# A change to a kernel

A Trainium2 kernel in raw Bass. Each change is traced through the code before it is run; then its result is given, and at the end why.

## The inputs

From the reference program:

~~~python
kernel_name = 'mk_adj_preln_d2_adj_r2_3a23d5'
_drawn_inputs = setup_inputs
def setup_inputs(seed: int=0):
    np.random.seed(seed)
    _w = jnp.asarray
    def _rec_inputs():
        import jax
        import jax.numpy as jnp
        _gk = jax.random.key(seed)
        x = -0.000929 + 1 * jax.random.normal(jax.random.fold_in(_gk, 1), (4096, 128), jnp.float32)
        _a = jax.random.bernoulli(jax.random.fold_in(_gk, 2), 0.00390625, (4096, 4096))
        _a = jnp.logical_or(_a, jnp.eye(4096, dtype=bool))
        _af = _a.astype(jnp.float32)
        adj = _af
        return (x, adj)
    x, adj = _rec_inputs()
    def _L0_gnn_setup():
        import jax, jax.numpy as jnp
        import numpy as np
        N, DIN, DOUT = (4096, 128, 128)
        NEG = -9000000000000000.0
        ALPHA = 0.2
        key = jax.random.key(seed)
        kx, ka, kw, ks, kr = jax.random.split(key, 5)
        X = jax.random.normal(kx, (N, DIN), dtype=jnp.float32)
        A = (jax.random.uniform(ka, (N, N)) < 0.01).astype(jnp.float32)
        A = A.at[jnp.arange(N), jnp.arange(N)].set(1.0)
        lim_w = float(np.sqrt(6.0 / (DIN + DOUT)))
        W = jax.random.uniform(kw, (DOUT, DIN), jnp.float32, -lim_w, lim_w)
        b = jnp.zeros((DOUT,), jnp.float32)
        lim_a = float(np.sqrt(6.0 / (DOUT + 1)))
        a_s = jax.random.uniform(ks, (DOUT, 1), jnp.float32, -lim_a, lim_a)
        a_r = jax.random.uniform(kr, (DOUT, 1), jnp.float32, -lim_a, lim_a)
        return {'X': X, 'A': A, 'W': W, 'b': b, 'a_s': a_s, 'a_r': a_r}
    _L0_gnn_all = _L0_gnn_setup()
    _L0_gnn_in = {k: v for k, v in _L0_gnn_all.items() if k in ('W', 'b', 'a_s', 'a_r')}
    del _L0_gnn_all
    def _L1_gnn_setup():
        import jax, jax.numpy as jnp
        import numpy as np
        N, D = (4096, 128)
        EDGE_PROB = 0.005
        COS_EPS = 1e-08
        key = jax.random.key(seed)
        kx, ka = jax.random.split(key)
        x = jax.random.normal(kx, (N, D), dtype=jnp.float32)
        adj = (jax.random.uniform(ka, (N, N)) < EDGE_PROB).astype(jnp.float32)
        return {'t': jnp.float32(0.0), 'x': x, 'adj': adj, 'alpha': jnp.float32(0.5), 'beta': jnp.float32(1.0)}
    _L1_gnn_all = _L1_gnn_setup()
    _L1_gnn_in = {k: v for k, v in _L1_gnn_all.items() if k in ('t', 'alpha', 'beta')}
    del _L1_gnn_all
    return {'x': x, 'adj': adj, 'L0_gnn_W': _L0_gnn_in['W'], 'L0_gnn_b': _L0_gnn_in['b'], 'L0_gnn_a_s': _L0_gnn_in['a_s'], 'L0_gnn_a_r': _L0_gnn_in['a_r'], 'L1_gnn_t': _L1_gnn_in['t'], 'L1_gnn_alpha': _L1_gnn_in['alpha'], 'L1_gnn_beta': _L1_gnn_in['beta']}
def setup_inputs(seed=0):
    import zlib
    import numpy as np
    out = dict(_drawn_inputs(seed))
    spreads = {'L0_gnn_b': (0.0, 0.1)}
    factors = {}
    for name, (base, spread) in spreads.items():
        noise = np.random.default_rng([zlib.crc32(name.encode()), seed]).standard_normal(out[name].shape)
        drawn = base * np.exp(spread * noise) if base else spread * noise
        out[name] = jnp.asarray(drawn.astype(out[name].dtype))
    for name, factor in factors.items():
        out[name] = (out[name] * factor).astype(out[name].dtype)
    return out
~~~

## The kernel

This version passes the check below.

~~~python
from contextlib import ExitStack
import concourse.bass as bass
from concourse import mybir
ALU = mybir.AluOpType
ACT = mybir.ActivationFunctionType
F32 = mybir.dt.float32
F16 = mybir.dt.float16
BF16 = mybir.dt.bfloat16
U8 = mybir.dt.uint8
U16 = mybir.dt.uint16
AX = mybir.AxisListType
P = 128
SLOPE = 0.2
LN_EPS = 1e-5
COS_EPS = 1e-8
HN_SCALE = 256.0
DH_SCALE = 1024.0
H_SCALE = 64.0
EDGE = 4.0
Y_SCALE = 16.0
def gat_then_cosine_diffusion(nc, x, adjT, WT, params, out):
    N, D = x.shape
    T = N // P
    CW = 1024
    C = N // CW
    R = CW // P
    HW = CW // 2
    RH = R // 2
    A = D + 1
    BK = 3
    NT = C * T
    SLOTS = 4
    ASLOTS = 4
    TP = T // 2
    assert D == P and N == C * CW
    assert T * EDGE < 256
    def bank(r):
        return r // BK, (r % BK) * A
    BANKS = [(k, min(BK, R - BK * k)) for k in range((R + BK - 1) // BK)]
    def wait(engine, semaphore, value):
        if not (isinstance(value, int) and value <= 0):
            engine.wait_ge(semaphore, value)
    with ExitStack() as ctx:
        def sb(name, shape, dt=F32):
            return ctx.enter_context(nc.sbuf_tensor(name, shape, dt))
        def sem(name):
            return ctx.enter_context(nc.semaphore(name))
        adj8 = sb("adj8", [P, NT, CW], U8)
        stage = sb("stage", [P, SLOTS, CW])
        cbuf = sb("cbuf", [P, T * A])
        gbuf = sb("gbuf", [P, T, A])
        res = sb("res", [P, T, D])
        wt = sb("wt", [P, 2, CW])
        degs = sb("degs", [P, 2, HW], U16)
        degb = sb("degb", [P, CW], BF16)
        ident = sb("ident", [P, P])
        ones = sb("ones", [1, P])
        ones16 = sb("ones16", [P, P], F16)
        onesb = sb("onesb", [P, 2], BF16)
        hcol = sb("hcol", [P, R], F16)
        bst = sb("bst", [P, R, 6])
        mv = sb("mv", [P, 2, R, 2])
        pow_in = sb("pow_in", [P, 3, T])
        rstd = sb("rstd", [P, T])
        dis = sb("dis", [P, T])
        invn = sb("invn", [P, T])
        half = sb("half", [P, T])
        nmr = sb("nmr", [P, T])
        ssq = sb("ssq", [P, T])
        disd = sb("disd", [P, T])
        vj = sb("vj", [P, T])
        gj = sb("gj", [P, T])
        rden = sb("rden", [P, R])
        sc = sb("sc", [P, 16])
        (C_RMAX, C_RTOP, C_M8R, C_M2R, C_MBS, C_BAS, C_EMA, C_SIG, C_MSIG,
         C_BSC, C_NB, C_E0, C_AS, C_T) = range(14)
        def col(k):
            return sc[:, k:k + 1]
        def row(ap, t):
            return ap[:, bass.ds(t, 1), :].squeeze(1)
        def flat(ap):
            return ap.rearrange("p a b -> p (a b)")
        SHIFT = 16
        cb = cbuf[:, SHIFT:SHIFT + N]
        h1 = cbuf[:, SHIFT:SHIFT + N].rearrange("p (t d) -> p t d", d=D)
        hp = cbuf[:, :].bitcast(F16)[:, 0:T * (2 * D + 1)].rearrange("p (t a) -> p t a", a=2 * D + 1)
        late = flat(adj8[:, NT - T:NT, :]).bitcast(F32)
        h0 = late[:, 0:T * D].rearrange("p (t d) -> p t d", d=D)
        h0T = late[:, T * D:2 * T * D]
        wk = flat(adj8[:, NT - T - 4:NT - T, :]).bitcast(F32)
        par_sb = wk[:, 0:4 * P + 4]
        w_sb, as_sb, bc_sb = wk[:, 0:P], wk[:, P:2 * P], wk[:, 2 * P:3 * P]
        ar_as = wk[:, 3 * P:3 * P + 2]
        alpha, beta = wk[:, 3 * P + 2:3 * P + 3], wk[:, 3 * P + 3:3 * P + 4]
        brow = wk[:, 3 * P + 4:4 * P + 5]
        wtr = wk[:, 4 * P + 8:4 * P + 8 + A]
        ws_sb = wk[:, 6 * P:7 * P]
        adj_pairs = flat(adj8[:, :, :]).bitcast(U16).rearrange("p (n i) -> p n i", i=HW)
        dh = flat(stage[:, :, :]).bitcast(F16).rearrange("p (t k d) -> p t k d", k=2, d=D)
        yp = flat(stage[:, 0:2, :]).bitcast(F16).rearrange("p (b k i) -> p b k i", b=2, k=2)
        fin = flat(stage[:, 2:4, :])[:, 0:R * A].rearrange("p (r a) -> p r a", a=A)
        hnT = flat(gbuf[:, :, :])[:, 0:N].bitcast(F16).rearrange("p (k i) -> p k i", k=2)
        hn = flat(degs[:, :, :]).bitcast(F32).rearrange("p (t d) -> p t d", d=D)
        tot = degb[:, :].bitcast(F32)[:, 0:A]
        a16 = wt[:, 0, :].bitcast(BF16).rearrange("p (s i) -> p s i", s=ASLOTS)
        hparts = wt[:, 1, :].bitcast(F16).rearrange("p (k t d) -> p k t d", k=2, d=D)
        ps = ctx.enter_context(nc.psum_tensor("ps", [P, 8, 512], F32))
        def area(k):
            return flat(ps[:, 2 * k:2 * k + 2, :])
        def first_bank(c):
            return 4 * (c % 2)
        def acc(fb, r, width):
            b, o = bank(r)
            return ps[:, fb + b, o:o + width]
        def accs(fb, k, n):
            return ps[:, fb + k, 0:n * A].rearrange("p (r a) -> p r a", a=A)
        x_loaded = [sem(f"x_loaded{q}") for q in range(C)]
        w_loaded = sem("w_loaded")
        stage_loaded = [sem(f"stage_loaded{s}") for s in range(SLOTS)]
        adj_kept = sem("adj_kept")
        consts_ready = sem("consts_ready")
        pow_asked = sem("pow_asked")
        pow_done = sem("pow_done")
        dve_step = sem("dve_step")
        wprod_ready = sem("wprod_ready")
        wprod_kept = sem("wprod_kept")
        nmr_ready = sem("nmr_ready")
        h0_ready = [sem(f"h0_ready{q}") for q in range(C)]
        h0T_psum = sem("h0T_psum")
        h0T_ready = sem("h0T_ready")
        H_psum = sem("H_psum")
        H_kept = sem("H_kept")
        s_psum = sem("s_psum")
        rmax_part = sem("rmax_part")
        rmax_row = sem("rmax_row")
        rmax_one = sem("rmax_one")
        rmax_all = sem("rmax_all")
        shift_ready = sem("shift_ready")
        vg_ready = sem("vg_ready")
        c_raw = sem("c_raw")
        scal_ready = sem("scal_ready")
        g_ready = sem("g_ready")
        c_ready = sem("c_ready")
        p_ready = sem("p_ready")
        p_used = sem("p_used")
        count_step = sem("count_step")
        degb_ready = sem("degb_ready")
        deg_psum = sem("deg_psum")
        acc_free = sem("acc_free")
        h1_ready = sem("h1_ready")
        ssq_ready = sem("ssq_ready")
        dh_hi = sem("dh_hi")
        dh_lo = sem("dh_lo")
        a16_dve = sem("a16_dve")
        a16_act = sem("a16_act")
        a16_used = sem("a16_used")
        d_free = [sem(f"d_free{k}") for k in range(2)]
        d_step = sem("d_step")
        hn_ready = sem("hn_ready")
        hnT_psum = sem("hnT_psum")
        hnT_hi = sem("hnT_hi")
        hnT_lo = sem("hnT_lo")
        hp_hi = sem("hp_hi")
        hp_ready = sem("hp_ready")
        tot_psum = sem("tot_psum")
        z_ready = sem("z_ready")
        q_ready = sem("q_ready")
        y_ready = sem("y_ready")
        yhi_ready = sem("yhi_ready")
        ylo_ready = sem("ylo_ready")
        y_used = sem("y_used")
        fin_step = sem("fin_step")
        out_ready = sem("out_ready")
        stored = sem("stored")
        xt = x.rearrange("(t p) d -> p t d", p=P)
        ot = out.rearrange("(t p) d -> p t d", p=P)
        at = adjT.rearrange("(t p) (c i) -> c t p i", p=P, i=CW)
        POW_LN0 = [q + 1 for q in range(C)]
        def POW_DIS(c):
            return C + 2 * c + 1
        def POW_LN1(c):
            return C + 2 * c + 2
        POW_NORM = 3 * C + 1
        block = ctx.enter_context(nc.Block())
        @block.sync
        def _(sp):
            sp.dma_start(par_sb, params).then_inc(w_loaded, 16)
            sp.dma_start(wtr[:, 0:D], WT).then_inc(w_loaded, 16)
            for q in range(C):
                sp.dma_start(res[:, q * R:(q + 1) * R, :], xt[:, q * R:(q + 1) * R, :]).then_inc(x_loaded[q], 16)
            def load(c, g, first):
                for s in range(SLOTS):
                    if not first:
                        sp.wait_ge(adj_kept, c * T + g * SLOTS + s - (SLOTS - 1))
                    sp.dma_start(stage[:, s, :], at[c, g * SLOTS + s]).then_inc(stage_loaded[s], 16)
            load(0, 0, True)
            with sp.Fori(1, T // SLOTS) as g:
                load(0, g, False)
            with sp.Fori(1, C) as c:
                with sp.Fori(0, T // SLOTS) as g:
                    load(c, g, False)
            for c in range(C):
                sp.wait_ge(out_ready, c + 1)
                sp.dma_start(ot[:, c * R:(c + 1) * R, :], res[:, c * R:(c + 1) * R, :]).then_inc(stored, 16)
            sp.wait_ge(stored, 16 * C)
        @block.gpsimd
        def _(pool):
            pool.memset(ident[:, :], 0.0).then_inc(consts_ready, 1)
            pool.memset(half[:, :], -0.5).then_inc(consts_ready, 1)
            pool.memset(ones[:, :], 1.0).then_inc(consts_ready, 1)
            pool.memset(ones16[:, :], 1.0).then_inc(consts_ready, 1)
            pool.memset(onesb[:, :], 1.0).then_inc(consts_ready, 1)
            pool.memset(hcol[:, :], H_SCALE).then_inc(consts_ready, 1)
            pool.wait_ge(consts_ready, 6)
            pool.affine_select(out=ident[:, :], in_=ident[:, :], compare_op=ALU.not_equal, fill=1.0, base=0,
                               pattern=[[-1, P]], channel_multiplier=1).then_inc(consts_ready, 1)
            chunk_cols = [slice(q * R, (q + 1) * R) for q in range(C)]
            asks = [(rstd, 0, w) for w in chunk_cols]
            for w in chunk_cols:
                asks += [(dis, 1, w), (rstd, 0, w)]
            asks.append((invn, 2, slice(0, T)))
            for k, (dst, src, w) in enumerate(asks):
                pool.wait_ge(pow_asked, k + 1)
                nc.gpsimd.tensor_tensor(dst[:, w], pow_in[:, src, w], half[:, w], ALU.pow).then_inc(pow_done, 1)
        @block.scalar
        def _(act):
            def normalize(dst, t):
                return nc.scalar.activation(dst, res[:, t, :], ACT.Relu, bias=nmr[:, t:t + 1], scale=rstd[:, t:t + 1])
            act.wait_ge(wprod_ready, 1)
            nc.scalar.activation(wtr[:, D:A], ps[:, 7, 128:129], ACT.Copy).then_inc(wprod_kept, 1)
            nc.scalar.activation(brow[:, D:A], ps[:, 7, 130:131], ACT.Copy).then_inc(wprod_kept, 1)
            nc.scalar.activation(col(C_BAS), ps[:, 7, 131:132], ACT.Copy).then_inc(wprod_kept, 1)
            nc.scalar.activation(ws_sb, ps[:, 7, 0:P], ACT.Copy).then_inc(wprod_kept, 1)
            nc.scalar.activation(col(C_EMA), alpha, ACT.Exp, scale=-1.0).then_inc(scal_ready, 1)
            for q in range(C):
                act.wait_ge(h0T_psum, q + 1)
                nc.scalar.activation(h0T[:, q * CW:(q + 1) * CW], area(q % 2), ACT.Copy).then_inc(h0T_ready, 1)
                if q % 2 == 0:
                    act.wait_ge(nmr_ready, q // 2 + 1)
                    for t in range(R):
                        ins = normalize(h0[:, (q + 1) * R + t, :], (q + 1) * R + t)
                    ins.then_inc(h0_ready[q + 1], 1)
            act.wait_ge(shift_ready, 1)
            nc.scalar.activation(gj[:, :], gbuf[:, :, D], ACT.Exp, bias=col(C_M2R), scale=SLOPE).then_inc(vg_ready, 1)
            nc.scalar.activation(vj[:, :], gbuf[:, :, D], ACT.Exp, bias=col(C_M8R), scale=1 - SLOPE).then_inc(vg_ready, 1)
            def c_exp(q):
                act.wait_ge(s_psum, q + 1)
                nc.scalar.activation(cb[:, q * CW:(q + 1) * CW], area(0 if q == 0 else 2), ACT.Exp, bias=col(C_MBS),
                                     scale=-(1 - SLOPE)).then_inc(c_raw, 1)
            def keep(g):
                for s in range(SLOTS):
                    act.wait_ge(stage_loaded[s], 16 * g + 16)
                    nc.scalar.activation(adj8[:, g * SLOTS + s, :], stage[:, s, :], ACT.Copy,
                                         scale=EDGE).then_inc(adj_kept, 1)
            GC = T // SLOTS
            c_exp(0)
            nc.scalar.activation(col(C_E0), col(C_NB), ACT.Exp).then_inc(scal_ready, 1)
            for q in range(1, C):
                keep(2 * q - 2)
                keep(2 * q - 1)
                c_exp(q)
            def norm1(c):
                act.wait_ge(nmr_ready, C // 2 + 1 + c)
                for t in range(c * R, (c + 1) * R):
                    ins = normalize(h1[:, t, :], t)
                ins.then_inc(h1_ready, 1)
            AHEAD = 5
            with act.Fori(2 * C - 2, GC + AHEAD) as g:
                keep(g)
            act.wait_ge(g_ready, C)
            act.wait_ge(c_ready, C)
            for c in range(C - 1):
                norm1(c)
                with act.Fori((c + 1) * GC + AHEAD, min((c + 2) * GC + AHEAD, C * GC)) as g:
                    keep(g)
            def dis_h(q):
                act.wait_ge(pow_done, POW_DIS(q))
                for t in range(q * R, (q + 1) * R):
                    ins = nc.scalar.activation(dh[:, t, 0, :], h1[:, t, :], ACT.Copy, scale=dis[:, t:t + 1])
                ins.then_inc(dh_hi, 1)
            def squares(q):
                act.wait_ge(h1_ready, q + 1)
                if q >= 1:
                    act.wait_ge(ssq_ready, q)
                for t in range(R):
                    ins = nc.scalar.activation(area(1)[:, t * D:(t + 1) * D], h1[:, q * R + t, :], ACT.Square,
                                               accum_out=ssq[:, q * R + t:q * R + t + 1])
                ins.then_inc(ssq_ready, 1)
            act.wait_ge(adj_kept, NT)
            for q in range(C - 1):
                dis_h(q)
            act.wait_ge(acc_free, C - 1)
            for q in range(C - 1):
                squares(q)
            def widen(c, hf, g):
                for s in range(ASLOTS // 2, ASLOTS):
                    k = (2 * c + hf) * T + g * ASLOTS + s
                    wait(act, a16_used, k - (ASLOTS - 1))
                    nc.scalar.activation(a16[:, s, :], adj8[:, c * T + g * ASLOTS + s, hf * HW:(hf + 1) * HW],
                                         ACT.Copy).then_inc(a16_act, 1)
            def make_hn(c, hf):
                for t in range(RH):
                    tile = c * R + hf * RH + t
                    ins = nc.scalar.activation(hn[:, t, :], row(h1, tile), ACT.Copy, scale=invn[:, bass.ds(tile, 1)])
                ins.then_inc(hn_ready, 1)
            def hnT_high(sub, hf):
                act.wait_ge(hnT_psum, sub)
                w = bass.ds((sub - 1) * HW, HW)
                nc.scalar.activation(hnT[:, 0, w], ps[:, 4 + hf, :], ACT.Copy).then_inc(hnT_hi, 1)
            def beside_diffusion(c, hf):
                sub = 2 * c + hf
                first = isinstance(c, int) and sub == 0
                widen(c, hf, 0)
                if first:
                    widen(c, hf, 1)
                    norm1(C - 1)
                    act.wait_ge(h1_ready, C)
                    dis_h(C - 1)
                    squares(C - 1)
                else:
                    hnT_high(sub, 1 - hf)
                    widen(c, hf, 1)
                    make_hn(c, hf)
                if hf == 1:
                    nc.scalar.activation(hparts[:, 0, :, :], h1[:, bass.ds(c * R, R), :], ACT.Copy,
                                         scale=H_SCALE).then_inc(hp_hi, 1)
                for g in range(2, GC):
                    widen(c, hf, g)
                    if first and g == 5:
                        act.wait_ge(pow_done, POW_NORM)
                        act.wait_ge(degb_ready, C)
                        make_hn(c, hf)
            act.wait_ge(p_used, NT)
            beside_diffusion(0, 0)
            beside_diffusion(0, 1)
            with act.Fori(1, C) as c:
                beside_diffusion(c, 0)
                beside_diffusion(c, 1)
            hnT_high(2 * C, 1)
            def expo(n, par):
                act.wait_ge(z_ready, n + 1)
                nc.scalar.activation(area(par), area(par), ACT.Exp, bias=col(C_NB),
                                     scale=col(C_BSC)).then_inc(q_ready, 1)
            def y_high(n, par):
                act.wait_ge(y_ready, n + 1)
                wait(act, y_used, n - 1)
                nc.scalar.activation(yp[:, par, 0, :], wt[:, par, :], ACT.Copy,
                                     scale=Y_SCALE).then_inc(yhi_ready, 1)
            act.wait_ge(a16_used, 2 * NT)
            expo(0, 0)
            expo(1, 1)
            y_high(0, 0)
            expo(2, 0)
            y_high(1, 1)
            with act.Fori(1, NT // 2 - 1) as k:
                expo(2 * k + 1, 1)
                y_high(2 * k, 0)
                expo(2 * k + 2, 0)
                y_high(2 * k + 1, 1)
            expo(NT - 1, 1)
            y_high(NT - 2, 0)
            y_high(NT - 1, 1)
        @block.tensor
        def _(pe):
            pe.wait_ge(w_loaded, 16 * 2)
            pe.matmul(ps[:, 7, 0:P], w_sb, as_sb, start=True, stop=True)
            pe.matmul(ps[:, 7, 128:129], w_sb, ar_as[:, 0:1], start=True, stop=True)
            pe.matmul(ps[:, 7, 130:132], bc_sb, ar_as, start=True, stop=True).then_inc(wprod_ready, 1)
            pe.wait_ge(consts_ready, 7)
            def turn_h0(q):
                pe.wait_ge(h0_ready[q], 1)
                if q >= 2:
                    pe.wait_ge(h0T_ready, q - 1)
                for t in range(R):
                    mm = pe.transpose(area(q % 2)[:, t * P:(t + 1) * P], h0[:, q * R + t, :], ident[:, :])
                mm.then_inc(h0T_psum, 1)
            turn_h0(0)
            for q in range(C):
                if q + 1 < C:
                    turn_h0(q + 1)
                pe.wait_ge(h0T_ready, q + 1)
                if q == 0:
                    pe.wait_ge(wprod_kept, 4)
                if q >= 1:
                    pe.wait_ge(H_kept, q)
                for t in range(R):
                    mm = pe.matmul(acc(4, t, A), h0T[:, (q * R + t) * P:(q * R + t + 1) * P], wtr,
                                   start=True, stop=True)
                mm.then_inc(H_psum, 1)
            def scores(q):
                for f in range(CW // 512):
                    mm = pe.matmul(ps[:, (0 if q == 0 else 4) + f, :], ws_sb,
                                   h0T[:, q * CW + f * 512:q * CW + (f + 1) * 512], start=True, stop=True)
                mm.then_inc(s_psum, 1)
            scores(0)
            pe.wait_ge(rmax_part, 1)
            pe.transpose(ps[0:1, 7, 256:256 + P], col(C_RMAX), ident[:, :]).then_inc(rmax_row, 1)
            pe.wait_ge(rmax_one, 1)
            pe.matmul(ps[:, 7, 400:401], ones[:, :], sc[0:1, C_RTOP:C_RTOP + 1],
                      start=True, stop=True).then_inc(rmax_all, 1)
            def attend(c, k, first=False):
                fb = first_bank(c)
                for par in range(2):
                    n = c * T + 2 * k + par
                    pe.wait_ge(p_ready, n + 1)
                    for r in range(R):
                        mm = pe.matmul(acc(fb, r, A), wt[:, par, r * P:(r + 1) * P], gbuf[:, 2 * k + par, :],
                                       start=first and par == 0 and r % BK == 0, stop=False, skip_group_check=True)
                    mm.then_inc(p_used, 1)
            def degrees(c):
                pe.wait_ge(degb_ready, c + 1)
                for r in range(R):
                    mm = pe.matmul(ps[:, first_bank(c) + 3, r:r + 1], degb[:, r * P:(r + 1) * P], onesb[:, 0:1],
                                   start=r == 0, stop=r == R - 1, skip_group_check=True)
                mm.then_inc(deg_psum, 1)
            for c in range(C):
                if c >= 2:
                    pe.wait_ge(acc_free, c - 1)
                attend(c, 0, True)
                if c == 0:
                    for q in range(1, C):
                        if q >= 2:
                            pe.wait_ge(c_raw, q)
                        scores(q)
                        pe.wait_ge(g_ready, q + 1)
                        attend(c, q)
                    rest = C
                else:
                    attend(c, 1)
                    degrees(c - 1)
                    rest = 2
                with pe.Fori(rest // 2, TP // 2) as kk:
                    attend(c, 2 * kk)
                    attend(c, 2 * kk + 1)
            degrees(C - 1)
            def diffuse(c, hf, t):
                k = (2 * c + hf) * (T // 2) + (t // ASLOTS) * (ASLOTS // 2) + t % (ASLOTS // 2) + 1
                pe.wait_ge(a16_dve if t % ASLOTS < ASLOTS // 2 else a16_act, k)
                if t % R == 0:
                    pe.wait_ge(dh_lo, t // R + 1)
                for r in range(RH):
                    mm = pe.matmul(ps[:, 2 * hf + r // 2, (r % 2) * 2 * D:(r % 2 + 1) * 2 * D],
                                   a16[:, t % ASLOTS, r * P:(r + 1) * P], dh[:, t, :, :].rearrange("p k d -> p (k d)"),
                                   start=t == 0 and r % 2 == 0, stop=t == T - 1, skip_group_check=True)
                mm.then_inc(a16_used, 1)
            def diffuse_half(c, hf):
                pe.wait_ge(d_free[hf], c + 1)
                for t in range(T - ASLOTS):
                    diffuse(c, hf, t)
                pe.wait_ge(hn_ready, 2 * c + hf + 1)
                for t in range(RH):
                    mm = pe.transpose(ps[:, 4 + hf, t * P:(t + 1) * P], hn[:, t, :], ident[:, :])
                mm.then_inc(hnT_psum, 1)
                for t in range(T - ASLOTS, T):
                    diffuse(c, hf, t)
            with pe.Fori(0, C) as c:
                diffuse_half(c, 0)
                pe.wait_ge(ssq_ready, C)
                diffuse_half(c, 1)
            def cosine(c, t, n, par):
                wait(pe, y_ready, n - 1)
                if isinstance(n, int) and n < 2:
                    pe.wait_ge(d_free[par], C + 1)
                for a, b in ((0, 0), (0, 1), (1, 0)):
                    for f in range(CW // 512):
                        mm = pe.matmul(ps[:, 2 * par + f, :], hnT[:, a, bass.ds(t * P, P)],
                                       hnT[:, b, bass.ds(c * CW + f * 512, 512)],
                                       start=(a, b) == (0, 0), stop=a == 1, skip_group_check=True)
                mm.then_inc(z_ready, 1)
            def weigh(t, n, par, first=False):
                pe.wait_ge(ylo_ready, n + 1)
                for r in range(R):
                    hi, lo = (yp[:, par, k, r * P:(r + 1) * P] for k in range(2))
                    pe.matmul(acc(4, r, A), hi, hp[:, t, 0:A], start=first and r % BK == 0, stop=False,
                              skip_group_check=True)
                    pe.matmul(acc(4, r, D), hi, hp[:, t, A:A + D], start=False, stop=False, skip_group_check=True)
                    mm = pe.matmul(acc(4, r, A), lo, hp[:, t, 0:A], start=False, stop=False, skip_group_check=True)
                mm.then_inc(y_used, 1)
            cosine(0, 0, 0, 0)
            cosine(0, 1, 1, 1)
            pe.wait_ge(hnT_lo, 2 * C)
            pe.wait_ge(hp_ready, C)
            for t in range(T):
                pe.matmul(ps[:, 7, 0:A], ones16[:, :], hp[:, t, 0:A], start=(t == 0), stop=False, skip_group_check=True)
                mm = pe.matmul(ps[:, 7, 0:D], ones16[:, :], hp[:, t, A:A + D], start=False, stop=(t == T - 1),
                               skip_group_check=True)
            mm.then_inc(tot_psum, 1)
            cosine(0, 2, 2, 0)
            AHEAD = 3
            for c in range(C):
                for t in range(4):
                    n = c * T + t
                    cosine(c, t + AHEAD, n + AHEAD, (t + AHEAD) % 2)
                    if t == 0 and c >= 1:
                        pe.wait_ge(acc_free, C + c)
                    weigh(t, n, t % 2, t == 0)
                with pe.Fori(1, T // 4 - 1) as g:
                    for s in range(4):
                        cosine(c, 4 * g + s + AHEAD, c * T + 4 * g + s + AHEAD, (s + AHEAD) % 2)
                        weigh(4 * g + s, c * T + 4 * g + s, s % 2)
                for t in range(T - 4, T):
                    n = c * T + t
                    if t + AHEAD < T:
                        cosine(c, t + AHEAD, n + AHEAD, (t + AHEAD) % 2)
                    elif c + 1 < C:
                        cosine(c + 1, t + AHEAD - T, n + AHEAD, (t + AHEAD) % 2)
                    weigh(t, n, t % 2)
        @block.vector
        def _(dve):
            class Chain:
                def __init__(self, semaphore, base=0):
                    self.semaphore, self.base, self.k = semaphore, base, 0
                def link(self, ins):
                    self.k += 1
                    ins.then_inc(self.semaphore, 1)
                    dve.wait_ge(self.semaphore, self.base + self.k)
            pro = Chain(dve_step)
            def statistics(c, m=0):
                for t in range(R):
                    ins = nc.vector.bn_stats(bst[:, t, :], res[:, c * R + t, :])
                pro.link(ins)
                for t in range(R):
                    ins = nc.vector.bn_aggr(mv[:, m, t, :], bst[:, t, :])
                pro.link(ins)
                nc.vector.tensor_scalar(pow_in[:, 0, c * R:(c + 1) * R], mv[:, m, :, 1], LN_EPS, None,
                                        ALU.add).then_inc(pow_asked, 1)
            def mean_shift(c, answer, m=0):
                dve.wait_ge(pow_done, answer)
                w = slice(c * R, (c + 1) * R)
                nc.vector.scalar_tensor_tensor(out=nmr[:, w], in0=mv[:, m, :, 0], scalar=-1.0, in1=rstd[:, w],
                                               op0=ALU.mult, op1=ALU.mult).then_inc(nmr_ready, 1)
            def center(q, m):
                w = slice(q * R, (q + 1) * R)
                pro.link(nc.vector.tensor_tensor(h0[:, w, :], res[:, w, :],
                                                 mv[:, m, :, 0:1].broadcast_to([P, R, D]), ALU.subtract))
            def norm0(q):
                dve.wait_ge(pow_done, POW_LN0[q])
                w = slice(q * R, (q + 1) * R)
                nc.vector.scalar_tensor_tensor(
                    out=h0[:, w, :], in0=h0[:, w, :], scalar=0.0, in1=rstd[:, w].unsqueeze(2).broadcast_to([P, R, D]),
                    op0=ALU.max, op1=ALU.mult).then_inc(h0_ready[q], 1)
            def keep_H(q):
                dve.wait_ge(H_psum, q + 1)
                for k, n in BANKS:
                    t0 = q * R + k * BK
                    ins = nc.vector.tensor_tensor(gbuf[:, t0:t0 + n, :], accs(4, k, n),
                                                  brow.unsqueeze(1).broadcast_to([P, n, A]), ALU.add)
                ins.then_inc(H_kept, 1)
            dve.wait_ge(x_loaded[0], 16)
            statistics(0, 0)
            center(0, 0)
            norm0(0)
            dve.wait_ge(x_loaded[1], 16)
            statistics(1, 1)
            dve.wait_ge(x_loaded[2], 16)
            statistics(2, 0)
            mean_shift(1, POW_LN0[1], 1)
            center(2, 0)
            norm0(2)
            dve.wait_ge(x_loaded[3], 16)
            statistics(3, 1)
            dve.wait_ge(scal_ready, 1)
            pro.link(nc.vector.tensor_scalar(col(C_T), col(C_EMA), 1.0, None, ALU.add))
            pro.link(nc.vector.reciprocal(col(C_SIG), col(C_T)))
            nc.vector.tensor_scalar(col(C_MSIG), col(C_SIG), -1.0, -1.0, ALU.mult, ALU.add)
            nc.vector.tensor_scalar(col(C_BSC), beta, 1.0 / HN_SCALE ** 2, None, ALU.mult)
            nc.vector.scalar_tensor_tensor(out=col(C_NB), in0=beta, scalar=-1.0, in1=beta, op0=ALU.mult, op1=ALU.min)
            mean_shift(3, POW_LN0[3], 1)
            dve.wait_ge(wprod_kept, 4)
            pro.link(nc.vector.tensor_scalar(col(C_AS), col(C_BAS), -(1 - SLOPE), None, ALU.mult))
            for q in range(C):
                keep_H(q)
            dve.wait_ge(H_kept, C)
            nc.vector.tensor_reduce(col(C_RMAX), gbuf[:, :, D], AX.X, ALU.max).then_inc(rmax_part, 1)
            dve.wait_ge(rmax_row, 1)
            nc.vector.tensor_reduce(sc[0:1, C_RTOP:C_RTOP + 1], ps[0:1, 7, 256:256 + P], AX.X,
                                    ALU.max).then_inc(rmax_one, 1)
            dve.wait_ge(rmax_all, 1)
            nc.vector.tensor_scalar(col(C_M2R), ps[:, 7, 400:401], -SLOPE, None, ALU.mult)
            pro.link(nc.vector.tensor_scalar(col(C_M8R), ps[:, 7, 400:401], -(1 - SLOPE), None, ALU.mult))
            nc.vector.tensor_tensor(col(C_MBS), col(C_AS), col(C_M8R), ALU.add).then_inc(shift_ready, 1)
            def scale_H(q):
                w = slice(q * R, (q + 1) * R)
                nc.vector.tensor_tensor(gbuf[:, w, 0:D], gbuf[:, w, 0:D],
                                        gj[:, w].unsqueeze(2).broadcast_to([P, R, D]), ALU.mult)
                nc.vector.tensor_copy(gbuf[:, w, D], gj[:, w]).then_inc(g_ready, 1)
            def cap_c(q):
                dve.wait_ge(c_raw, q + 1)
                w = slice(q * CW, (q + 1) * CW)
                nc.vector.tensor_scalar(cb[:, w], cb[:, w], 1.0, None, ALU.min).then_inc(c_ready, 1)
            def edge_weights(c, t, par, first=False):
                n = c * T + t
                dve.wait_ge(adj_kept, n + 1)
                if not first:
                    dve.wait_ge(p_used, n - 1)
                nc.vector.scalar_tensor_tensor(out=wt[:, par, :], in0=cb[:, c * CW:(c + 1) * CW],
                                               scalar=vj[:, bass.ds(t, 1)], in1=adj8[:, n, :],
                                               op0=ALU.max, op1=ALU.mult).then_inc(p_ready, 1)
            def count_edges(c, k):
                m = c * TP + k
                if isinstance(k, int) and k == 0:
                    return
                if isinstance(k, int) and k == 1:
                    wait(dve, degb_ready, c)
                    before = adj_pairs[:, 2 * m - 2:2 * m, :]
                else:
                    dve.wait_ge(count_step, m - 1)
                    before = degs[:, :, :]
                nc.vector.tensor_tensor(degs[:, :, :], before, adj_pairs[:, bass.ds(2 * m, 2), :],
                                        ALU.add).then_inc(count_step, 1)
            def sum_counts(c):
                dve.wait_ge(count_step, (c + 1) * TP - 1)
                wait(dve, deg_psum, c)
                even, odd = (degs[:, k, :].bitcast(U8) for k in range(2))
                nc.vector.tensor_tensor(degb[:, :], even, odd, ALU.add).then_inc(degb_ready, 1)
                dve.sem_inc(count_step, 1)
            def edge_pair(c, k, first=False):
                edge_weights(c, 2 * k, 0, first)
                edge_weights(c, 2 * k + 1, 1, first)
                count_edges(c, k)
            def ask_dis(c):
                dve.wait_ge(deg_psum, c + 1)
                nc.vector.tensor_scalar(pow_in[:, 1, c * R:(c + 1) * R], ps[:, first_bank(c) + 3, 0:R], EDGE,
                                        1.0 / (EDGE * DH_SCALE ** 2), ALU.max, ALU.mult).then_inc(pow_asked, 1)
            def add_attention(c):
                fb = first_bank(c)
                dve.wait_ge(p_used, (c + 1) * T)
                for k, n in BANKS:
                    ins = nc.vector.reciprocal(rden[:, k * BK:k * BK + n], accs(fb, k, n)[:, :, D])
                pro.link(ins)
                for r in range(R):
                    dst = res[:, c * R + r, :]
                    ins = nc.vector.scalar_tensor_tensor(out=dst, in0=acc(fb, r, D), scalar=rden[:, r:r + 1],
                                                         in1=dst, op0=ALU.mult, op1=ALU.add)
                ins.then_inc(acc_free, 1)
            def x1_statistics(c):
                dve.wait_ge(acc_free, c + 1)
                statistics(c)
            dve.wait_ge(vg_ready, 2)
            scale_H(0)
            cap_c(0)
            dve.wait_ge(c_ready, 1)
            edge_weights(0, 0, 0, True)
            edge_weights(0, 1, 1, True)
            scale_H(1)
            scale_H(2)
            edge_pair(0, 1)
            cap_c(1)
            scale_H(3)
            edge_pair(0, 2)
            cap_c(2)
            edge_pair(0, 3)
            cap_c(3)
            with dve.Fori(2, TP // 2) as kk:
                edge_pair(0, 2 * kk)
                edge_pair(0, 2 * kk + 1)
            sum_counts(0)
            dve.wait_ge(c_ready, C)
            for c in range(1, C):
                edge_pair(c, 0)
                add_attention(c - 1)
                edge_pair(c, 1)
                edge_pair(c, 2)
                ask_dis(c - 1)
                x1_statistics(c - 1)
                edge_pair(c, 3)
                mean_shift(c - 1, POW_LN1(c - 1))
                with dve.Fori(2, TP // 2) as kk:
                    edge_pair(c, 2 * kk)
                    edge_pair(c, 2 * kk + 1)
                sum_counts(c)
            def dis_h_low(q):
                dve.wait_ge(dh_hi, q + 1)
                for t in range(q * R, (q + 1) * R):
                    ins = nc.vector.scalar_tensor_tensor(out=dh[:, t, 1, :], in0=h1[:, t, :], scalar=dis[:, t:t + 1],
                                                         in1=dh[:, t, 0, :], op0=ALU.mult, op1=ALU.subtract)
                ins.then_inc(dh_lo, 1)
            def widen(c, hf, g):
                for s in range(ASLOTS // 2):
                    k = (2 * c + hf) * T + g * ASLOTS + s
                    wait(dve, a16_used, k - (ASLOTS - 1))
                    nc.vector.tensor_copy(a16[:, s, :],
                                          adj8[:, c * T + g * ASLOTS + s, hf * HW:(hf + 1) * HW]).then_inc(a16_dve, 1)
            def take_diffusion(chain, c, hf, part):
                dve.wait_ge(a16_used, (2 * c + hf + 1) * T)
                for r in range(RH):
                    tile = c * R + hf * RH + r
                    o = (r % 2) * 2 * D + part * D
                    ins = nc.vector.scalar_tensor_tensor(
                        out=row(res, tile), in0=ps[:, 2 * hf + r // 2, o:o + D], scalar=disd[:, bass.ds(tile, 1)],
                        in1=row(res, tile), op0=ALU.mult, op1=ALU.add)
                if part:
                    chain.link(ins)
                else:
                    ins.then_inc(d_free[hf], 1)
            def hnT_low(sub, hf):
                dve.wait_ge(hnT_hi, sub)
                w = bass.ds((sub - 1) * HW, HW)
                nc.vector.tensor_tensor(hnT[:, 1, w], ps[:, 4 + hf, :], hnT[:, 0, w], ALU.subtract).then_inc(hnT_lo, 1)
            def drop_h1(chain, c):
                w = bass.ds(c * R, R)
                chain.link(nc.vector.scalar_tensor_tensor(out=res[:, w, :], in0=h1[:, w, :], scalar=col(C_MSIG),
                                                          in1=res[:, w, :], op0=ALU.mult, op1=ALU.add))
            def split_h1(chain, c):
                w = bass.ds(c * R, R)
                dve.wait_ge(hp_hi, c + 1)
                chain.link(nc.vector.scalar_tensor_tensor(out=hparts[:, 1, :, :], in0=h1[:, w, :], scalar=H_SCALE,
                                                          in1=hparts[:, 0, :, :], op0=ALU.mult, op1=ALU.subtract))
            def place_hp(c):
                w = bass.ds(c * R, R)
                nc.vector.tensor_copy(hp[:, w, D], hcol[:, :])
                nc.vector.tensor_copy(hp[:, w, 0:D], hparts[:, 0, :, :])
                nc.vector.tensor_copy(hp[:, w, A:A + D], hparts[:, 1, :, :]).then_inc(hp_ready, 1)
            def beside_diffusion(chain, c, hf):
                sub = 2 * c + hf
                for g in range(T // ASLOTS):
                    widen(c, hf, g)
                    if g == 1:
                        hnT_low(sub, 1 - hf)
                        take_diffusion(chain, c - 1 + hf, 1 - hf, 1)
                    if g == 2:
                        take_diffusion(chain, c - 1 + hf, 1 - hf, 0)
                    if g == 3 and hf == 0:
                        drop_h1(chain, c)
                    if g == 3 and hf == 1:
                        split_h1(chain, c)
                    if g == 4 and hf == 1:
                        place_hp(c)
            nc.vector.tensor_scalar(disd[:, 0:TP], dis[:, 0:TP], 1.0 / (EDGE * DH_SCALE ** 2), None,
                                    ALU.mult).then_inc(d_free[0], 1)
            dis_h_low(0)
            dve.wait_ge(p_used, NT)
            widen(0, 0, 0)
            add_attention(C - 1)
            ask_dis(C - 1)
            x1_statistics(C - 1)
            dis_h_low(1)
            mean_shift(C - 1, POW_LN1(C - 1))
            nc.vector.tensor_scalar(disd[:, TP:T], dis[:, TP:T], 1.0 / (EDGE * DH_SCALE ** 2), None,
                                    ALU.mult).then_inc(d_free[1], 1)
            widen(0, 0, 1)
            dis_h_low(2)
            widen(0, 0, 2)
            widen(0, 0, 3)
            drop_h1(pro, 0)
            widen(0, 0, 4)
            dve.wait_ge(ssq_ready, C)
            nc.vector.tensor_scalar(pow_in[:, 2, :], ssq[:, :], COS_EPS ** 2, 1.0 / HN_SCALE ** 2,
                                    ALU.max, ALU.mult).then_inc(pow_asked, 1)
            widen(0, 0, 5)
            dis_h_low(C - 1)
            widen(0, 0, 6)
            widen(0, 0, 7)
            beside_diffusion(pro, 0, 1)
            with dve.Fori(1, C) as c:
                chain = Chain(d_step, (c - 1) * 4)
                beside_diffusion(chain, c, 0)
                beside_diffusion(chain, c, 1)
            hnT_low(2 * C, 1)
            take_diffusion(pro, C - 1, 1, 1)
            take_diffusion(pro, C - 1, 1, 0)
            def mask(n, par):
                dve.wait_ge(q_ready, n + 1)
                wait(dve, ylo_ready, n - 1)
                nc.vector.scalar_tensor_tensor(out=wt[:, par, :], in0=area(par), scalar=col(C_E0),
                                               in1=adj8[:, n, :], op0=ALU.subtract, op1=ALU.mult).then_inc(y_ready, 1)
            def y_low(n, par):
                dve.wait_ge(yhi_ready, n + 1)
                nc.vector.scalar_tensor_tensor(out=yp[:, par, 1, :], in0=wt[:, par, :], scalar=Y_SCALE,
                                               in1=yp[:, par, 0, :], op0=ALU.mult,
                                               op1=ALU.subtract).then_inc(ylo_ready, 1)
            def take_sums(c):
                dve.wait_ge(y_used, (c + 1) * T)
                if c >= 1:
                    dve.wait_ge(out_ready, c)
                for k, n in BANKS:
                    ins = nc.vector.tensor_tensor(fin[:, k * BK:k * BK + n, :], accs(4, k, n),
                                                  tot[:, :].unsqueeze(1).broadcast_to([P, n, A]), ALU.add)
                ins.then_inc(acc_free, 1)
            def finish(c):
                dve.wait_ge(acc_free, C + 1 + c)
                pro.link(nc.vector.reciprocal(rden[:, :], fin[:, :, D]))
                pro.link(nc.vector.tensor_scalar(rden[:, :], rden[:, :], col(C_SIG), None, ALU.mult))
                for r in range(R):
                    dst = res[:, c * R + r, :]
                    ins = nc.vector.scalar_tensor_tensor(out=dst, in0=fin[:, r, 0:D], scalar=rden[:, r:r + 1],
                                                         in1=dst, op0=ALU.mult, op1=ALU.add)
                ins.then_inc(out_ready, 1)
            def mask_pair(k):
                mask(2 * k + 1, 1)
                y_low(2 * k, 0)
                mask(2 * k + 2, 0)
                y_low(2 * k + 1, 1)
            dve.wait_ge(scal_ready, 2)
            mask(0, 0)
            mask_pair(0)
            dve.wait_ge(tot_psum, 1)
            nc.vector.tensor_scalar(tot[:, :], ps[:, 7, 0:A], col(C_E0), EDGE * Y_SCALE, ALU.mult, ALU.mult)
            mask_pair(1)
            for c in range(C):
                if c >= 1:
                    mask_pair(c * TP)
                    mask_pair(c * TP + 1)
                with dve.Fori(c * TP + 2, c * TP + 4) as k:
                    mask_pair(k)
                if c >= 1:
                    finish(c - 1)
                with dve.Fori(c * TP + 4, (c + 1) * TP - (c == C - 1)) as k:
                    mask_pair(k)
                if c == C - 1:
                    mask(NT - 1, 1)
                    y_low(NT - 2, 0)
                    y_low(NT - 1, 1)
                take_sums(c)
            for hf in range(2):
                dve.wait_ge(d_free[hf], C + 1)
            finish(C - 1)
def kernel(**inputs):
    import numpy as _np
    import concourse.bacc as _bacc
    from concourse import mybir as _mybir
    from concourse.bass_utils import run_bass_kernel_spmd as _run
    x = _np.ascontiguousarray(inputs["x"])
    n = x.shape[1]
    b = _np.asarray(inputs["L0_gnn_b"])
    W = _np.asarray(inputs["L0_gnn_W"])
    a_s = _np.asarray(inputs["L0_gnn_a_s"])
    columns = [W, _np.broadcast_to(a_s, (n, n)), _np.broadcast_to(b[:, None], (n, n)),
               _np.asarray(inputs["L0_gnn_a_r"]), a_s,
               _np.broadcast_to(_np.asarray(inputs["L1_gnn_alpha"]), (n, 1)),
               _np.broadcast_to(_np.asarray(inputs["L1_gnn_beta"]), (n, 1)),
               _np.broadcast_to(b[None, :], (n, n))]
    arrays = {"x": x, "adjT": _np.asarray(inputs["adj"]).T, "WT": W.T, "params": _np.concatenate(columns, axis=1)}
    arrays = {k: _np.ascontiguousarray(v) for k, v in arrays.items()}
    nc = _bacc.Bacc("TRN2", target_bir_lowering=False, num_devices=1)
    args = [nc.dram_tensor(k, v.shape, _mybir.dt.from_np(v.dtype), kind="ExternalInput").ap()
            for k, v in arrays.items()]
    args.append(nc.dram_tensor("out", x.shape, _mybir.dt.from_np(x.dtype), kind="ExternalOutput").ap())
    gat_then_cosine_diffusion(nc, *args)
    r = _run(nc, [arrays], core_ids=[0])
    return r.results[0]["out"]
~~~

## The check

Each version is built for the chip and then run in the instruction-level simulator with its race detector on. The run must end, and the outputs must be finite and agree with the reference within bounds. A version can fail by a data race, a semaphore race, a deadlock, NaN or inf, wrong values, a read of memory that it has not written, or a refusal by the build. The simulator fills memory that was never written with NaN and refuses most reads of bytes that still belong to an earlier tile. The race detector takes semaphore waits and drains, with what follows from them, as order. Queue order serves between TensorE's matmuls and transposes, except in the row-tile case below; on another engine it does not order a compute instruction's write after an earlier compute instruction's read, whatever the distance. It also counts as data races, when nothing orders them, two engines on one PSUM bank and 32-partition quadrant, reads included; two matmuls from different row tiles of one tiling mode into one bank and quadrant; and two Pool instructions in which different Q7 cores both read or both write the same 16 partitions, the cores being counted from each operand's start partition. A wait on an engine's compute instruction covers its earlier compute instructions. Most reads of SBUF or PSUM bytes last written under another tensor's name are refused, padding included.

## Change 1, to the kernel above

~~~diff
--- before.py
+++ after.py
@@ -240,6 +240,12 @@
                     for t in range(R):
                         ins = normalize(h0[:, (q + 1) * R + t, :], (q + 1) * R + t)
                     ins.then_inc(h0_ready[q + 1], 1)
+            def keep(g):
+                for s in range(SLOTS):
+                    act.wait_ge(stage_loaded[s], 16 * g + 16)
+                    nc.scalar.activation(adj8[:, g * SLOTS + s, :], stage[:, s, :], ACT.Copy,
+                                         scale=EDGE).then_inc(adj_kept, 1)
+            keep(0)
             act.wait_ge(shift_ready, 1)
             nc.scalar.activation(gj[:, :], gbuf[:, :, D], ACT.Exp, bias=col(C_M2R), scale=SLOPE).then_inc(vg_ready, 1)
             nc.scalar.activation(vj[:, :], gbuf[:, :, D], ACT.Exp, bias=col(C_M8R), scale=1 - SLOPE).then_inc(vg_ready, 1)
@@ -247,17 +253,12 @@
                 act.wait_ge(s_psum, q + 1)
                 nc.scalar.activation(cb[:, q * CW:(q + 1) * CW], area(0 if q == 0 else 2), ACT.Exp, bias=col(C_MBS),
                                      scale=-(1 - SLOPE)).then_inc(c_raw, 1)
-            def keep(g):
-                for s in range(SLOTS):
-                    act.wait_ge(stage_loaded[s], 16 * g + 16)
-                    nc.scalar.activation(adj8[:, g * SLOTS + s, :], stage[:, s, :], ACT.Copy,
-                                         scale=EDGE).then_inc(adj_kept, 1)
             GC = T // SLOTS
             c_exp(0)
             nc.scalar.activation(col(C_E0), col(C_NB), ACT.Exp).then_inc(scal_ready, 1)
             for q in range(1, C):
-                keep(2 * q - 2)
-                keep(2 * q - 1)
+                with act.Fori((1, 2, 6)[q - 1], (2, 6, 9)[q - 1]) as g:
+                    keep(g)
                 c_exp(q)
             def norm1(c):
                 act.wait_ge(nmr_ready, C // 2 + 1 + c)
@@ -265,10 +266,9 @@
                     ins = normalize(h1[:, t, :], t)
                 ins.then_inc(h1_ready, 1)
             AHEAD = 5
-            with act.Fori(2 * C - 2, GC + AHEAD) as g:
+            with act.Fori(9, GC + AHEAD) as g:
                 keep(g)
             act.wait_ge(g_ready, C)
-            act.wait_ge(c_ready, C)
             for c in range(C - 1):
                 norm1(c)
                 with act.Fori((c + 1) * GC + AHEAD, min((c + 2) * GC + AHEAD, C * GC)) as g:
@@ -414,17 +414,23 @@
                                    start=r == 0, stop=r == R - 1, skip_group_check=True)
                 mm.then_inc(deg_psum, 1)
             for c in range(C):
+                if c == 1:
+                    pe.wait_ge(c_raw, C)
                 if c >= 2:
                     pe.wait_ge(acc_free, c - 1)
                 attend(c, 0, True)
                 if c == 0:
+                    scores(1)
                     for q in range(1, C):
-                        if q >= 2:
-                            pe.wait_ge(c_raw, q)
-                        scores(q)
                         pe.wait_ge(g_ready, q + 1)
                         attend(c, q)
-                    rest = C
+                    for q in range(2, C):
+                        with pe.Fori(2 * (q - 1), 2 * q) as kk:
+                            attend(c, 2 * kk)
+                            attend(c, 2 * kk + 1)
+                        pe.wait_ge(c_raw, q)
+                        scores(q)
+                    rest = 4 * (C - 1)
                 else:
                     attend(c, 1)
                     degrees(c - 1)
@@ -548,24 +554,24 @@
                 ins.then_inc(H_kept, 1)
             dve.wait_ge(x_loaded[0], 16)
             statistics(0, 0)
+            dve.wait_ge(x_loaded[1], 16)
+            statistics(1, 1)
             center(0, 0)
             norm0(0)
-            dve.wait_ge(x_loaded[1], 16)
-            statistics(1, 1)
+            mean_shift(1, POW_LN0[1], 1)
             dve.wait_ge(x_loaded[2], 16)
             statistics(2, 0)
-            mean_shift(1, POW_LN0[1], 1)
+            dve.wait_ge(x_loaded[3], 16)
+            statistics(3, 1)
             center(2, 0)
             norm0(2)
-            dve.wait_ge(x_loaded[3], 16)
-            statistics(3, 1)
+            mean_shift(3, POW_LN0[3], 1)
             dve.wait_ge(scal_ready, 1)
             pro.link(nc.vector.tensor_scalar(col(C_T), col(C_EMA), 1.0, None, ALU.add))
             pro.link(nc.vector.reciprocal(col(C_SIG), col(C_T)))
             nc.vector.tensor_scalar(col(C_MSIG), col(C_SIG), -1.0, -1.0, ALU.mult, ALU.add)
             nc.vector.tensor_scalar(col(C_BSC), beta, 1.0 / HN_SCALE ** 2, None, ALU.mult)
             nc.vector.scalar_tensor_tensor(out=col(C_NB), in0=beta, scalar=-1.0, in1=beta, op0=ALU.mult, op1=ALU.min)
-            mean_shift(3, POW_LN0[3], 1)
             dve.wait_ge(wprod_kept, 4)
             pro.link(nc.vector.tensor_scalar(col(C_AS), col(C_BAS), -(1 - SLOPE), None, ALU.mult))
             for q in range(C):
@@ -645,18 +651,16 @@
             scale_H(1)
             scale_H(2)
             edge_pair(0, 1)
-            cap_c(1)
             scale_H(3)
             edge_pair(0, 2)
-            cap_c(2)
             edge_pair(0, 3)
-            cap_c(3)
             with dve.Fori(2, TP // 2) as kk:
                 edge_pair(0, 2 * kk)
                 edge_pair(0, 2 * kk + 1)
             sum_counts(0)
-            dve.wait_ge(c_ready, C)
             for c in range(1, C):
+                cap_c(c)
+                dve.wait_ge(c_ready, c + 1)
                 edge_pair(c, 0)
                 add_attention(c - 1)
                 edge_pair(c, 1)
~~~

### Trace

1. The hunks in order.
 - ACT prologue: `keep` is defined earlier, and `keep(0)` runs before the `shift_ready` wait (adj8 tiles 0-3, `adj_kept` 1-4).
 - ACT: the keeps between `c_exp` calls become loops over g = 1, then 2-5, then 6-8.
 - ACT: the tail loop starts at 9, and the wait `c_ready >= C` goes.
 - PE: `c_raw >= C` is waited before chunk 1. `scores(1)` follows `attend(0,0)`. `scores(2)` and `scores(3)` (banks 4, 5) move into the attend loops, and `rest` = 12.
 - DVE prologue: the order of statistics, center, norm0 and mean_shift changes (`mv`, `bst`, `nmr`, `h0`, `pow_asked`).
 - DVE main part: `cap_c(1..3)` moves to the head of each chunk, with a wait on `c_ready >= c+1`.

2. Constants: T=32, C=4, R=8, TP=16, NT=128, GC=8, SLOTS=4.

3. Early `keep(0)`. It writes adj8 tiles 0-3. The aliases are `late` on tiles 96-127 and `wk` on tiles 92-95, so nothing overlaps. It waits `stage_loaded[s] >= 16`, and SP issues `load(0, 0, True)` with no wait on compute. ACT cannot hang there.

4. Keep coverage. 0; 1; 2,3,4,5; 6,7,8; then Fori(9, 13) gives 9-12; then Fori(13, 21), (21, 29), (29, 32). Every g from 0 to 31 appears once, in order, so `stage_loaded[s] >= 16*g+16` and SP's `adj_kept` waits keep their meaning. SP reloads slot s for group g after `adj_kept >= 4g+s-3`, which is that slot's previous keep.

5. PE coverage for c=0. attend 0; then 1, 2, 3; then kk=2,3 gives k=4-7; kk=4,5 gives 8-11; the final Fori(12//2=6, 8) gives 12-15. All sixteen pairs run once and in order, so `p_ready >= n+1` and `p_used` counts match DVE. `g_ready >= 4` is waited before attend(0,3), hence before any gbuf tile 8 or above. Tiles 2-5 need only `scale_H(0)`, and stronger waits hold.

6. Can PE, ACT and DVE wait in a circle?
 - `scores(1)` needs attend(0,0), p_ready 2. DVE needs adj_kept 2 (keep 0) and c_raw 1 (c_exp(0), fed by `scores(0)`). ACT's `c_exp(1)` waits s_psum 2; keep(1) precedes it and needs only DMA.
 - `scores(2)` follows pair 7, tile 15: adj_kept 16 is keep(3). ACT performs keeps 2-5 after `c_exp(1)` and before `c_exp(2)`, so this is available. `c_raw >= 2` is `c_exp(1)`, already fed.
 - `scores(3)` follows pair 11, tile 23: adj_kept 24 is keep(5), which lies before `c_exp(2)`. `c_raw >= 3` is `c_exp(2)`, fed by `scores(2)`.
 - attend(1,0) waits `c_raw >= 4`, from `c_exp(3)`, fed by `scores(3)` issued before; keeps 6-8 need only DMA.
 The margin is real on every trip; no cycle.

7. DVE side of the same circle. `cap_c(1)` comes after `sum_counts(0)` and waits c_raw 2, already needed by `scores(2)`. `cap_c(2)` and `cap_c(3)` wait c_raw 3 and 4, which depend only on chunk 0's progress. ACT's `norm1(0)` waits nmr_ready 3, from mean_shift(0) after edge_pair(1,3), which reads tiles up to 39: adj_kept 40 is keep(9), and keeps to 12 precede `norm1(0)`. No stall.

8. PSUM banks. Chunk 0 accumulates in banks 0-2 while scores 1-3 use banks 4 and 5. `c_exp(q)` reads `area(2)`, banks 4 and 5. Between `scores(1)` and `scores(2)` PE waits c_raw 2; before `scores(3)`, c_raw 3. Chunk 1 has first_bank 4 and would overwrite bank 4 while `c_exp(3)` reads: the line `pe.wait_ge(c_raw, C)` at c == 1 closes it. `scores(1)` against DVE's `keep_H` reads of banks 4-6: PE waited `rmax_part`, incremented after `dve.wait_ge(H_kept, C)`. A start flag in bank 4 clears bits only there, by the Trainium skill's PSUM page, so banks 0-2 keep accumulating.

9. Removed ACT wait on `c_ready`. It stood before `norm1(c)`, which writes h1 chunk c over cb chunk c. Could DVE still be capping or reading that chunk? `norm1(c)` waits nmr_ready 3+c; mean_shift(c) is issued after `add_attention(c)`, which waited p_used (c+1)*32, and after all `edge_weights(c, ...)` and `cap_c(c)`. A wait on a DVE compute instruction covers the earlier compute ones. While `norm1(c)` runs, DVE may be in `cap_c(c+1)` or `cap_c(c+2)`, on disjoint columns. The write of one chunk never meets a pending cap.

10. The same removal and the aliased adj8 tiles. keep(23) writes `wk`, keep(24) and later write h0/h0T; both fall after `c_exp(3)`, which waited s_psum 4, so PE is finished with h0T and `ws_sb`. DVE's reads of `beta` and `brow` precede shift_ready, which ACT waited.

11. `cap_c(c)` then edge_weights(c): c_ready is incremented once per cap, in the order 0, 1, 2, 3, all by DVE; `c_ready >= c+1` names exactly the cap just issued, so the same-engine read after write has its semaphore. edge_weights(0) reads only chunk 0 while ACT writes chunks 1-3.

12. DVE prologue, mv reuse. statistics(2,0) overwrites mv[:,0]; its last reader is center(0,0), linked. statistics(3,1) overwrites mv[:,1]; its last reader is now `mean_shift(1, ..., 1)`, which is not linked. Is the write after read ordered? statistics(2,0) follows with two `pro.link` waits on later DVE instructions, and those cover mean_shift(1). Closed. bst: each bn_aggr is linked before the next bn_stats. center(2,0) reads mv[:,0], which statistics(3,1) leaves alone. mean_shift(3) reads mv[:,1] after the links.

13. pow order: pow_asked rises for chunks 0, 1, 2, 3, matching Pool's `asks`; norm0(0) waits pow_done 1, mean_shift(1) waits 2, norm0(2) waits 3, mean_shift(3) waits 4. nmr_ready becomes 1 then 2, as ACT expects for chunks 1 and 3. x_loaded waits precede each statistics. norm0(0) now also waits for x_loaded[1] and statistics(1,1), neither of which depends on PE or ACT. mean_shift(3) before the scal_ready wait delays nothing another engine must supply.

14. Column scalars: C_NB is written before shift_ready is raised, and ACT's `C_E0` read comes after that wait. The scal_ready count 2 cannot arrive before DVE's wait for 1, since ACT needs shift_ready first.

15. New loop forms: Fori(1, 2) is a single trip of a body already used with a runtime g, and the PE loops use the same `attend(c, 2 * kk)` expressions. No new operand, dtype or buffer enters.

16. Weighing. No fault was met. The riskiest new access is attend(1,0) writing banks 4-6 after the late `scores(3)`, held by `pe.wait_ge(c_raw, C)`; next is `norm1` over cb without the `c_ready` wait, held by the nmr_ready wait. The values computed are the same. The forecast is a pass.

Verdict before the run: it passes the check (chance of passing: 92 in 100).

### Result

The version passed the check.

## Why change 1 passed

A near version deadlocked:

~~~text
DeadlockException: Deadlock detected!
simulate(): machine quiescent with 12 timeline(s) still parked — deadlock:
  Core 0: ACT waits for DVE, DVE waits for ACT.
  The program has branches, so an instruction said to be still to come may never run.
  Core 0: ACT is stuck at I-420 (EventSemaphore, just before kernel.py:228): c_ready (Sem135) is 2 and must be >= 4. DVE I-4994 (TensorScalarPtr, kernel.py:597) would add 1, but comes 25 instructions after I-4897, where DVE is stuck; 1 more instruction would add to it.
[cut]
~~~

From that version to this one:

~~~diff
--- before.py
+++ after.py
@@ -270,5 +270,4 @@
                 keep(g)
             act.wait_ge(g_ready, C)
-            act.wait_ge(c_ready, C)
             for c in range(C - 1):
                 norm1(c)
~~~

The change moves `cap_c(2)` and `cap_c(3)` behind whole chunks of edge weights. `cap_c(2)` is now issued only after chunk 1, whose last `edge_weights` waits `adj_kept` 64. When ACT leaves the `act.Fori(9, GC + AHEAD)` loop it has kept groups 0 to 12, so `adj_kept` can reach only 52.

An ACT wait for all four caps at that point closes a circle, and the near version kept `act.wait_ge(c_ready, C)` there. Its message shows `c_ready` at 2 where ACT needs 4, with DVE stuck before I-4994, which would add 1. The message does not name DVE's semaphore; likely it is `adj_kept` at tile 52. Deleting the line is the only difference.

The deleted wait also ordered the caps before `norm1(c)` overwrites `cb` with `h1`. That order remains: `norm1` waits `act.wait_ge(nmr_ready, C // 2 + 1 + c)`, and `mean_shift(c)` stands on DVE after `cap_c(c)` and after every read of that chunk. For c = 0 it needs tiles only to 39, and 52 are kept, so ACT proceeds.

The rule comes from the check as stated: a wait on an engine's compute instruction covers its earlier compute instructions. The circle comes from the code and the message.

On a chip. No chip run of this version is shown, and a pass in the simulator leaves that open.

The trace in hindsight. The forecast was right. Step 9 decided the ordering and step 7 the progress: `norm1(0)` needs `adj_kept` 40 while 52 are available. Neither step says that the deleted wait would have hung.

Step 9 has one false statement: DVE "may be in `cap_c(c+1)` or `cap_c(c+2)`" during `norm1(c)`. `cap_c(c+1)` is complete, since `mean_shift(c)` follows it and its `c_ready` wait. `cap_c(c+2)` needs `adj_kept` 64 for c = 0 and 96 for c = 1, while ACT has kept 52 and 84; for c = 2 `cap_c(4)` does not exist. The conclusion survives.

The pass settles the doubts in steps 6, 8 and 12 for the simulator. No step rested on left-out lines.

To carry over. When producer steps are moved later on one engine, recount every wait for their full total on the engine that feeds them. If such a wait is deleted, find the remaining wait that still orders the overwrite of the shared buffer.
